# A change to a kernel

A Trainium2 kernel in raw Bass. Each change is traced through the code before it is run; then its result is given, and at the end why.

## The inputs

The reference program's inputs, by name, type and shape:

~~~text
x: float32 [8, 128, 256]
ctx_2048: float32 [8, 128, 256]
mask_1xSxS2_ff0: float32 [1, 128, 128]
L0_xattn_Wq: float32 [256, 2048]
L0_xattn_bq: float32 [2048]
L0_xattn_Wk: float32 [256, 512]
L0_xattn_bk: float32 [512]
L0_xattn_Wv: float32 [256, 512]
L0_xattn_bv: float32 [512]
L0_xattn_Wo: float32 [2048, 256]
L0_xattn_qn_w: float32 [128]
L0_xattn_kn_w: float32 [128]
L0_ffn_gate_weight: float32 [32, 256]
L0_ffn_gate_up_proj: float32 [32, 192, 256]
L0_ffn_down_proj: float32 [32, 256, 96]
L1_xattn_wq: float32 [256, 256]
L1_xattn_bq: float32 [256]
L1_xattn_wkv: float32 [512, 256]
L1_xattn_bkv: float32 [512]
L1_xattn_wp: float32 [256, 256]
L1_xattn_bp: float32 [256]
L1_ffn_gate_w: float32 [1024, 256]
L1_ffn_gate_b: float32 [1024]
L1_ffn_val_w: float32 [1024, 256]
L1_ffn_val_b: float32 [1024]
L1_ffn_out_w: float32 [256, 1024]
L1_ffn_out_b: float32 [256]
~~~

## The kernel

This version passes the check below. Parts that the changes do not touch are left out, as marked.

~~~python
from contextlib import ExitStack
import concourse.bass as bass
from concourse import mybir
P = 128
BANK = 512
F32 = mybir.dt.float32
F32R = mybir.dt.float32r
BF16 = mybir.dt.bfloat16
ALU = mybir.AluOpType
ACT = mybir.ActivationFunctionType
AX_X = mybir.AxisListType.X
B, S, D = 8, 128, 256
T = B * S
KC = D // P
NH0, NKV0, HD0 = 16, 4, 128
GH = NH0 // NKV0
NE, TOPK, INTER = 32, 8, 96
MT = NE * INTER // P
THRESHOLD = 0.8
NH1 = 16
# ... lines 21 to 26 stand in the diff
WA_SLOTS = NKV0 - 1
WM = 2 * KC * P + D
BQ, BP, BG, BV, BO = (slice(a, a + n) for a, n in (
    (0, D), (D, D), (2 * D, HIDDEN), (2 * D + HIDDEN, HIDDEN), (2 * D + 2 * HIDDEN, D)))
LAST_PHASE = 4
# ... lines 32 to 35 left out
    def sb(self, name, shape, dt=F32):
        return self.ctx.enter_context(self.nc.sbuf_tensor(name, shape, dt))
# ... lines 38 to 46 left out
def cols(t, at, n):
    return bass.ds(t * n + at, n)
def constants_and_first_norm(nc, io, k):
    with ExitStack() as ctx:
        m = Mem(nc, ctx)
        bank = banks(k)
        stats = m.sb("a_stats", [P, B, 6])
        mv = m.sb("a_mv", [P, B, 2])
        rstd = m.sb("a_rstd", [P, B])
        vpe = m.sb("a_vpe", [P, B])
# ... lines 57 to 60 left out
        zeroed, half, ident_done, hm_steps = (m.sem(f"a_{n}") for n in ("zeroed", "half", "ident", "hm"))
# ... lines 62 to 65 left out
        def _(sp):
            sp.dma_start(k.x_res[:, :, :], io["x"].rearrange("b p d -> p b d")).then_inc(s_x, 16)
# ... lines 68 to 74 left out
        def _(pool):
            nc.gpsimd.memset(k.ident[:, :], 0.0).then_inc(zeroed, 1)
            nc.gpsimd.memset(k.neg_half[:, :], -0.5).then_inc(half, 1)
# ... lines 78 to 80 left out
            nc.gpsimd.affine_select(out=k.ident[:, :], in_=k.ident[:, :], compare_op=ALU.not_equal, fill=1.0,
# ... lines 82 to 89 left out
            nc.gpsimd.tensor_scalar(vpe[:, :], mv[:, :, 1], 1e-5, None, ALU.add).then_inc(vpe_done, 1)
            pool.wait_ge(vpe_done, 1)
            pool.wait_ge(half, 1)
            nc.gpsimd.tensor_tensor(rstd[:, :], vpe[:, :], k.neg_half[:, 0:B], ALU.pow).then_inc(rstd_done, 1)
        @block.vector
        def _(dve):
            dve.wait_ge(s_x, 16)
            for t in range(B):
                nc.vector.bn_stats(stats[:, t, :], k.x_res[:, t, :]).then_inc(stats_done, 1)
            for t in range(B):
                dve.wait_ge(stats_done, t + 1)
                nc.vector.bn_aggr(mv[:, t, :], stats[:, t, :]).then_inc(mv_done, 1)
            dve.wait_ge(rstd_done, 1)
            for t in range(B):
                nc.vector.tensor_scalar(xn[:, t, :], k.x_res[:, t, :], mv[:, t, 0:1], rstd[:, t:t + 1],
                                        ALU.subtract, ALU.mult).then_inc(xn_done, 1)
        @block.tensor
        def _(pe):
            pe.wait_ge(ident_done, 1)
            for t in range(B):
                pe.wait_ge(xn_done, t + 1)
                for c in range(KC):
                    last = nc.tensor.transpose(bank[t][:, c * P:(c + 1) * P], xn[:, t, c * P:(c + 1) * P], k.ident[:, :])
                last.then_inc(xt_done, 1)
        @block.scalar
        def _(act):
            act.dma_start(k.norm_w[:, :], io["norm_w"]).then_inc(k.norm_w_loaded, 16)
            act.dma_start(k.mask[:, :], io["mask"][0]).then_inc(k.mask_loaded, 16)
            for t in range(B):
                act.wait_ge(xt_done, t + 1)
                nc.scalar.activation(k.xn_t[:, :, t * P:(t + 1) * P], bank[t][:, 0:D].rearrange("p (c n) -> p c n", c=KC), ACT.Copy)
def layer0_attention(nc, io, k):
    with ExitStack() as ctx:
# ... lines 123 to 145 left out
        ahead = ("qkv_ready", "pt_ready", "ol_ready", "scores_read", "y_added", "exp_done", "sq_done", "qt_ready",
                 "kt_ready", "q_turned", "k_turned", "pv_done", "wo_done", "p_turned", "probn_done", "kn_done",
                 "v_ready", "ssum_done", "rnorm_done")
        plain = ("pt_high", "v_high", "slot_hi", "slot_lo", "proj_done", "sume_done", "scores_done", "nmax_done", "rinv_done", "oh_ready")
        s = {n: m.sem(f"b_{n}") for n in ahead + plain}
# ... lines 151 to 154 left out
        def done(eng, name, n):
            eng.wait_ge(s[name], n + (2 if name in ahead else 1))
        def freed(eng, name, n):
            eng.wait_ge(s[name], n + 1)
        def start_ahead(eng, *names):
            for name in names:
                eng.sem_inc(s[name], 1)
# ... lines 162 to 165 left out
        def program(eng, step, before=None, split=None):
            if before:
                before(0)
            if split:
                split(0)
            for b in (-1, 0):
                for g in range(NKV0):
                    if split and b == -1 and g < NKV0 - 1:
                        split(g + 1)
                    step(b, g)
            with eng.Fori(1, B - 2) as b:
                for g in range(NKV0):
                    step(b, g)
            for b, steps in ((B - 2, NKV0), (B - 1, NKV0), (B, 2)):
                for g in range(steps):
                    step(b, g)
# ... lines 182 to 188 left out
        def _(pe):
# ... lines 190 to 197 left out
            def turn_probs(b, g, n):
                done(pe, "probn_done", n)
                freed(pe, "pt_ready", n)
                for r in range(GH):
                    last = nc.tensor.transpose(ps_pt[:, r * P:(r + 1) * P], probn[:, r * P:(r + 1) * P], k.ident[:, :])
# ... lines 203 to 210 left out
            def out_proj(b, g, n):
# ... lines 212 to 215 left out
                if g == 0:
                    freed(pe, "y_added", b)
# ... lines 218 to 241 left out
            def turn_q(b, g, n):
                done(pe, "qkv_ready", n)
                freed(pe, "qt_ready", n)
                for r in range(GH):
                    last = nc.tensor.transpose(ps_qt[:, r * P:(r + 1) * P], qkv[:, g % 2, r * P:(r + 1) * P], k.ident[:, :])
                last.then_inc(s["q_turned"], 1)
            def turn_k(b, g, n):
                done(pe, "kn_done", n)
                freed(pe, "kt_ready", n)
                nc.tensor.transpose(ps_kt[:, 0:P], kn[:, :], k.ident[:, :]).then_inc(s["k_turned"], 1)
            def step(b, g):
# ... lines 253 to 260 left out
            program(pe, step)
        @block.vector
        def _(dve):
# ... lines 264 to 269 left out
            def masked_scores(b, g, n):
# ... lines 271 to 273 left out
                for r in range(GH):
                    last = nc.vector.scalar_tensor_tensor(sc[:, r * P:(r + 1) * P], ps_s[:, r * P:(r + 1) * P],
                                                          rnorm[:, g, r:r + 1], k.mask[:, :], ALU.mult, ALU.add)
# ... lines 277 to 299 left out
            def add_out(b, g, n):
                if g == NKV0 - 1:
                    done(dve, "wo_done", n)
                    x_b = k.x_res[:, bass.ds(b, 1), :].rearrange("p o d -> p (o d)")
                    nc.vector.tensor_tensor(x_b, x_b, ps_y[:, 0:D], ALU.add).then_inc(s["y_added"], 1)
            def add_bias(b, g, n):
# ... lines 306 to 313 left out
                nc.vector.tensor_tensor(qkv[:, g % 2, 0:4 * P], ps_q[:, :], bias[:, 0:4 * P], ALU.add)
                nc.vector.tensor_tensor(qkv[:, g % 2, 4 * P:6 * P], ps_kv[:, 0:2 * P], bias[:, 4 * P:6 * P],
                                        ALU.add).then_inc(s["qkv_ready"], 1)
            def sum_squares(b, g, n):
                done(dve, "sq_done", n)
                freed(dve, "rnorm_done", n)
                nc.vector.tensor_reduce(ssum[:, :], sq[:, :].rearrange("p (r e) -> p r e", r=5), AX_X,
                                        ALU.add).then_inc(s["ssum_done"], 1)
            def step(b, g):
# ... lines 323 to 336 left out
            start_ahead(dve, "v_ready", "qkv_ready", "pt_ready", "ol_ready", "scores_read", "y_added", "ssum_done")
            dve.wait_ge(k.norm_w_loaded, 16)
            nc.vector.scalar_tensor_tensor(k.key_scale[:, :], k.norm_w[:, 0:1], float(HD0) ** 0.5, k.norm_w[:, 1:2],
                                           ALU.mult, ALU.mult).then_inc(scaled, 1)
            dve.wait_ge(k.mask_loaded, 16)
            program(dve, step, low_parts, split)
        @block.scalar
        def _(act):
            def high_parts(b):
                if type(b) is not int or 0 < b < B:
                    act.wait_ge(s["proj_done"], b * NKV0)
                if type(b) is not int or b < B:
                    nc.scalar.activation(xh[:, :, :], k.xn_t[:, :, cols(b, 0, P)], ACT.Copy)
                    nc.scalar.activation(ch[:, :, :], k.ctx_t[:, :, cols(b, 0, P)], ACT.Copy).then_inc(s["slot_hi"], 1)
            def high_part_of_probs(b, g, n):
                done(act, "p_turned", n)
                freed(act, "pv_done", n)
                nc.scalar.activation(pth[:, :], ps_pt[:, :], ACT.Copy).then_inc(s["pt_high"], 1)
            def exps(b, g, n):
                done(act, "nmax_done", n)
                freed(act, "probn_done", n)
                for r in range(GH):
                    last = nc.scalar.activation(prob[:, r * P:(r + 1) * P], sc[:, r * P:(r + 1) * P], ACT.Exp,
                                                bias=nmax[:, r:r + 1], accum_out=rsum[:, r:r + 1])
                last.then_inc(s["exp_done"], 1)
            def high_part_of_out(b, g, n):
# ... lines 363 to 365 left out
                nc.scalar.activation(oh[:, g % 2, :], ps_o[:, :], ACT.Copy).then_inc(s["oh_ready"], 1)
# ... lines 367 to 370 left out
            def keep_q(b, g, n):
                done(act, "q_turned", n)
                nc.scalar.activation(qt[:, g, :], ps_qt[:, :], ACT.Copy).then_inc(s["qt_ready"], 1)
            def keep_k(b, g, n):
                done(act, "k_turned", n)
                nc.scalar.activation(kt[:, g, :], ps_kt[:, 0:P], ACT.Copy, scale=k.key_scale[:, 0:1]).then_inc(s["kt_ready"], 1)
            def keep_v(b, g, n):
                if type(b) is not int or b > 0:
                    done(act, "pv_done", n - NKV0)
                nc.scalar.activation(vh[:, g, :], qkv[:, g % 2, 5 * P:6 * P], ACT.Copy).then_inc(s["v_high"], 1)
            def step(b, g):
# ... lines 382 to 390 left out
            def split(g):
                act.wait_ge(k.wa_loaded[g % WA_SLOTS], 16 * (g // WA_SLOTS + 1))
                for part, sem in ((PROJ, proj_hi), (OUT, out_hi)):
                    nc.scalar.activation(k.wa_hi[:, g, part], k.wa_raw[:, g % WA_SLOTS, part], ACT.Copy).then_inc(sem, 1)
# ... lines 395 to 397 left out
            program(act, step, high_parts, split)
        @block.gpsimd
        def _(pool):
            def inverse_norms(b, g, n):
                done(pool, "ssum_done", n)
                nc.gpsimd.tensor_tensor(sume[:, :], ssum[:, :], k.eps_a[:, :], ALU.add).then_inc(s["sume_done"], 1)
                done(pool, "sume_done", n)
                nc.gpsimd.tensor_tensor(rnorm[:, g, :], sume[:, :], k.neg_half[:, 0:5], ALU.pow).then_inc(s["rnorm_done"], 1)
                done(pool, "rnorm_done", n)
                freed(pool, "k_turned", n)
                nc.gpsimd.tensor_tensor(kn[:, :], qkv[:, g % 2, 4 * P:5 * P], rnorm[:, g, 4:5].broadcast_to([P, P]),
                                        ALU.mult).then_inc(s["kn_done"], 1)
            def normed_probs(b, g, n):
                done(pool, "rinv_done", n)
                freed(pool, "p_turned", n)
                nc.gpsimd.tensor_tensor(probn[:, :].rearrange("p (r e) -> p r e", r=GH),
                                        prob[:, :].rearrange("p (r e) -> p r e", r=GH),
                                        rinv[:, :].rearrange("p (r o) -> p r o", o=1).broadcast_to([P, GH, P]),
                                        ALU.mult).then_inc(s["probn_done"], 1)
            def step(b, g):
# ... lines 418 to 424 left out
            program(pool, step, split=split)
def router_and_layer1_keys(nc, io, k):
    with ExitStack() as ctx:
# ... lines 428 to 445 left out
        stats = m.sb("c_stats", [P, B, 6])
        mv = m.sb("c_mv", [P, B, 2])
        vpe = m.sb("c_vpe", [P, B])
# ... lines 449 to 471 left out
        names = ("gw_loaded", "gw_hi", "gw_lo", "stats", "mv", "vpe", "rstd", "xn_ready", "x_turned", "x_hi", "x_lo",
# ... lines 473 to 498 left out
        def _(pool):
            pool.wait_ge(s["mv"], B)
            nc.gpsimd.tensor_scalar(vpe[:, :], mv[:, :, 1], 1e-5, None, ALU.add).then_inc(s["vpe"], 1)
            pool.wait_ge(s["vpe"], 1)
            nc.gpsimd.tensor_tensor(rstd[:, :], vpe[:, :], k.neg_half[:, 0:B], ALU.pow).then_inc(s["rstd"], 1)
# ... lines 504 to 514 left out
        def _(dve):
            for t in range(B):
                nc.vector.bn_stats(stats[:, t, :], k.x_res[:, t, :]).then_inc(s["stats"], 1)
            for t in range(B):
                dve.wait_ge(s["stats"], t + 1)
                nc.vector.bn_aggr(mv[:, t, :], stats[:, t, :]).then_inc(s["mv"], 1)
# ... lines 521 to 526 left out
            nc.vector.tensor_scalar(scale[:, :], amax[:, :], 1.0 / 127.0, 1e-8, ALU.mult, ALU.max).then_inc(s["row_scales"], 1)
            dve.wait_ge(s["rstd"], 1)
            for t in range(B):
                nc.vector.tensor_scalar(xn[:, t, :], k.x_res[:, t, :], mv[:, t, 0:1], rstd[:, t:t + 1],
                                        ALU.subtract, ALU.mult).then_inc(s["xn_ready"], 1)
# ... lines 532 to 542 left out
            nc.vector.tensor_reduce(wsum[:, 2:3], k.wf[:, 2, :], AX_X, ALU.add, apply_absolute_value=True).then_inc(s["sums"], 1)
# ... lines 544 to 555 left out
            nc.vector.tensor_tensor(logit[:, :, :], logits, by_token(nmax[:, :], NE), ALU.add).then_inc(s["probs"], 1)
            dve.wait_ge(s["exps"], 1)
            chained(nc.vector.tensor_reduce(esum[:, :], ex[:, :, :], AX_X, ALU.add))
            chained(nc.vector.reciprocal(einv[:, :], esum[:, :]))
            chained(nc.vector.tensor_tensor(prob[:, :, 0:NE], ex[:, :, :], by_token(einv[:, :], NE), ALU.mult))
# ... lines 561 to 563 left out
            chained(nc.vector.tensor_reduce(tsum[:, 0, :], top[:, :, :], AX_X, ALU.add))
            chained(nc.vector.tensor_scalar(tsum[:, 0, :], tsum[:, 0, :], 1e-12, None, ALU.max))
            chained(nc.vector.reciprocal(tinv[:, 0, :], tsum[:, 0, :]))
            chained(nc.vector.tensor_tensor(cum[:, :, :], top[:, :, :], by_token(tinv[:, 0, :], TOPK), ALU.mult))
            for j in range(1, TOPK):
                chained(nc.vector.tensor_tensor(cum[:, :, j], cum[:, :, j - 1], cum[:, :, j], ALU.add))
# ... lines 570 to 572 left out
            chained(nc.vector.scalar_tensor_tensor(kept[:, :, 1:], cum[:, :, 0:TOPK - 1], THRESHOLD, top[:, :, 1:],
                                                   ALU.is_lt, ALU.mult))
            nc.vector.tensor_tensor(find[:, :, 1:], kept[:, :, 1:], left[:, :, 1:], ALU.add)
            chained(nc.vector.tensor_reduce(tsum[:, 1, :], kept[:, :, :], AX_X, ALU.add))
# ... lines 577 to 582 left out
            chained(nc.vector.tensor_tensor(sel[:, :, :], sel[:, :, :], prob[:, :, 0:NE], ALU.mult))
            nc.vector.tensor_tensor(comb[:, :, :], sel[:, :, :], by_token(tinv[:, 1, :], NE), ALU.mult).then_inc(s["comb_ready"], 1)
# ... lines 585 to 587 left out
            chained(nc.vector.tensor_scalar(k.gamma[:, :], ps_logit_t[0][:, 0:3], 1.0 / (D * HIDDEN), 1e-5, ALU.mult, ALU.max))
            nc.vector.reciprocal(k.ginv[:, :], k.gamma[:, :])
        @block.scalar
        def _(act):
            act.wait_ge(s["gw_loaded"], 16)
            nc.scalar.activation(gw_hi[:, :, :], gw[:, :, :], ACT.Copy).then_inc(s["gw_hi"], 1)
            nc.scalar.activation(ctx_hi[:, :, :], k.ctx_t[:, :, :], ACT.Copy).then_inc(s["kv_hi"], 1)
            act.wait_ge(s["wkv_loaded"], 16)
            nc.scalar.activation(wkv_hi[:, :, :], wkv[:, :, :], ACT.Copy).then_inc(s["kv_hi"], 1)
            for t in range(B):
                act.wait_ge(s["x_turned"], t + 1)
                nc.scalar.activation(k.xn_hi[:, :, t * P:(t + 1) * P], bank[t][:, 0:D].rearrange("p (c n) -> p c n", c=KC),
                                     ACT.Copy).then_inc(s["x_hi"], 1)
# ... lines 601 to 605 left out
            nc.scalar.activation(logit_t[:, T // 2:], ps_logit_t[1][0:NE, :], ACT.Copy).then_inc(s["logits_t_kept"], 1)
            act.wait_ge(k.w_loaded[0], 16)
            nc.scalar.activation(k.w_hi[:, 0, :], k.raw[:, 0, :], ACT.Copy).then_inc(s["w_hi"], 1)
            act.wait_ge(s["probs"], 1)
            nc.scalar.activation(ex[:, :, :], logit[:, :, :], ACT.Exp).then_inc(s["exps"], 1)
            act.wait_ge(s["row_scales"], 3)
            for r in range(2 * KC):
                last = nc.scalar.activation(wqp[:, r, :], wqp[:, r, :], ACT.Copy, bias=RND, scale=inv[:, r:r + 1])
# ... lines 614 to 620 left out
            for n in range(4, 8):
                act.wait_ge(s["side_made"], n + 1)
                nc.scalar.activation(k.v1[:, 2 * (n - 4):2 * (n - 3), :], side[n % 3][:, :].rearrange("p (b d) -> p b d", b=2),
                                     ACT.Copy).then_inc(s["side_kept"], 1)
            act.wait_ge(s["comb_turned"], 1)
            nc.scalar.activation(comb_t[:, T // 2:], ps_comb[1][0:NE, :], ACT.Copy).then_inc(s["comb_kept"], 1)
            for n in range(8, 10):
                act.wait_ge(s["side_made"], n + 1)
                nc.scalar.activation(k.wqp_t[:, n - 8, :, :], side[n % 3][:, :].rearrange("p (c n) -> p c n", c=KC),
                                     ACT.Copy, bias=-RND).then_inc(s["side_kept"], 1)
            act.wait_ge(s["side_made"], 11)
            nc.scalar.activation(k.scale_qp[:, :], side[10 % 3][:, :], ACT.Copy).then_inc(s["side_kept"], 1)
        @block.tensor
        def _(pe):
            for t in range(B):
                pe.wait_ge(s["xn_ready"], t + 1)
                for c in range(KC):
                    last = nc.tensor.transpose(bank[t][:, c * P:(c + 1) * P], xn[:, t, c * P:(c + 1) * P], k.ident[:, :])
# ... lines 639 to 650 left out
            for t in range(B):
                last = nc.tensor.transpose(ps_logit[:, t * NE:(t + 1) * NE], logit_t[:, t * P:(t + 1) * P], k.ident[0:NE, 0:NE])
# ... lines 653 to 683 left out
            for t in range(B):
                last = nc.tensor.transpose(ps_comb[t // 4][0:NE, t % 4 * P:(t % 4 + 1) * P], comb[:, t, :], k.ident[:, :])
            last.then_inc(s["comb_turned"], 1)
            pe.wait_ge(s["clipped"], 1)
            for n in range(8, 10):
                ps = side_free(n)
                for r in range(KC):
                    for c in range(KC):
                        last = nc.tensor.transpose(ps[:, c * D + r * P:c * D + (r + 1) * P],
                                                   rounded[:, (n - 8) * KC + r, c * P:(c + 1) * P], k.ident[:, :])
                last.then_inc(s["side_made"], 1)
            ps = side_free(10)
            pe.wait_ge(s["scale_cols"], 1)
# ... lines 697 to 702 stand in the diff
        ps_g, ps_u = banks(k, 0, 2), banks(k, 2, 2)
        acc = banks(k, 4, 4)
        HALF = T // 2
        raw, w_hi, w_lo, w_loaded = k.raw, k.w_hi, k.w_lo, k.w_loaded
        weight = m.sb("d_weight", [P, 3, T])
        silu = m.sb("d_silu", [P, 2, HALF])
        gu = m.sb("d_gu", [P, 2, HALF])
        h = m.sb("d_h", [P, 2, HALF])
# ... lines 711 to 719 stand in the diff
        SEGMENTS = [(j, max(q * INTER, j * P) - j * P, min((q + 1) * INTER, (j + 1) * P) - j * P, q)
                    for j in range(3) for q in range(4) if q * INTER < (j + 1) * P and (q + 1) * INTER > j * P]
        def done(eng, name, n):
            eng.wait_ge(s[name], n + (2 if name in ahead else 1))
        def freed(eng, name, n):
            if type(n) is not int or n >= 2:
                eng.wait_ge(s[name], n)
        def stage(i, u, lag, work):
            i, u = (i, u - lag) if u >= lag else (i - 1, u - lag + 6)
            if type(i) is not int or 0 <= i < MT // 3:
                work(i, u // 2, u % 2, i * 6 + u)
        def program(eng, step):
            for u in range(6):
                step(0, u)
            with eng.Fori(1, MT // 3 - 1) as i:
                for u in range(6):
                    step(i, u)
            for i, steps in ((MT // 3 - 1, 6), (MT // 3, 2)):
                for u in range(steps):
                    step(i, u)
        def next_tile(i, u, work):
            j = u // 2 + 1
            if u % 2 == 0 and not (type(i) is int and i * 3 + j >= MT):
# ... lines 743 to 746 left out
        def _(sp):
            def load(i, j):
                if type(i) is not int:
                    sp.wait_ge(s["lo_done"], i * 3 + (j - 1))
                    sp.dma_start(raw[:, j, :], io["wm"][bass.ds(i * 3 + j, 1)].rearrange("o p n -> p (o n)")
                                 ).then_inc(w_loaded[j], 16)
                    sp.wait_ge(s["h_done"], i * 6 + (2 * j - 3))
                for jj, a, b, q in SEGMENTS:
                    if jj == j:
                        sp.dma_start(weight[a:b, j, :], k.comb_dram[bass.ds(i * 4 + q, 1), :].broadcast_to([b - a, T])
# ... lines 757 to 760 left out
            with sp.Fori(1, MT // 3) as i:
# ... lines 762 to 764 left out
        def _(pe):
            def gate_up(i, j, half, n):
# ... lines 767 to 769 left out
                for ps, at in ((ps_g[half], 0), (ps_u[half], KC * P)):
                    for c in range(KC):
                        hi, lo = (w[:, j, at + c * P:at + (c + 1) * P] for w in (w_hi, w_lo))
                        x_hi, x_lo = (x[:, c, half * HALF:(half + 1) * HALF] for x in (k.xn_hi, k.xn_lo))
# ... lines 774 to 776 left out
                last.then_inc(s["gate_up_done"], 1)
            def down(i, j, half, n):
                done(pe, "h_lo_done", n)
                first = type(i) is int and i == 0 and j == 0
                for c in range(KC):
                    hi, lo = (w[:, j, 2 * KC * P + c * P:2 * KC * P + (c + 1) * P] for w in (w_hi, w_lo))
                    out = acc[2 * c + half]
                    nc.tensor.matmul(out[:, :], hi, h_hi[:, half, :], start=first, stop=False, skip_group_check=True)
                    nc.tensor.matmul(out[:, :], hi, h_lo[:, half, :], start=False, stop=False, skip_group_check=True)
                    last = nc.tensor.matmul(out[:, :], lo, h_hi[:, half, :], start=False, stop=True, skip_group_check=True)
                last.then_inc(s["down_done"], 1)
            def step(i, u):
                stage(i, u, 0, gate_up)
# ... lines 790 to 797 stand in the diff
                for c in range(KC):
                    last = nc.tensor.transpose(ps[:, c * P:(c + 1) * P], y_t[:, c, t * P:(t + 1) * P], k.ident[:, :])
                last.then_inc(s["y_turned"], 1)
        @block.scalar
        def _(act):
            def hi_part(i, j):
                act.wait_ge(w_loaded[j], i * 16 + 16)
                if type(i) is not int or i > 0:
                    act.wait_ge(s["down_done"], i * 6 + (2 * j - 3))
                nc.scalar.activation(w_hi[:, j, :], raw[:, j, :], ACT.Copy).then_inc(s["hi_done"], 1)
            def silus(i, j, half, n):
                done(act, "gate_up_done", n)
                freed(act, "gu_done", n)
                nc.scalar.activation(silu[:, half, :], ps_g[half][:, :], ACT.Silu).then_inc(s["silu_done"], 1)
            def h_high(i, j, half, n):
                done(act, "h_done", n)
                freed(act, "down_done", n)
                nc.scalar.activation(h_hi[:, half, :], h[:, half, :], ACT.Copy).then_inc(s["h_hi_done"], 1)
            def step(i, u):
# ... lines 817 to 819 left out
                if type(i) is int and i == 0:
                    nc.scalar.activation(piece(k.wf, u), piece(k.wf, u), ACT.Copy, bias=RND, scale=k.ginv[:, u // 2:u // 2 + 1]
                                         ).then_inc(s["piece_rounded"], 1)
                    if u >= 1:
                        integers(u - 1)
            def integers(n):
                act.wait_ge(s["piece_clipped"], n + 1)
                nc.scalar.activation(piece(k.w_ffn, n), piece(k.wf, n), ACT.Copy, bias=-RND)
# ... lines 828 to 835 stand in the diff
            def lo_part(i, j):
                dve.wait_ge(s["hi_done"], i * 3 + (j + 1))
                nc.vector.tensor_tensor(w_lo[:, j, :], raw[:, j, :], w_hi[:, j, :].bitcast(F32),
                                        ALU.subtract).then_inc(s["lo_done"], 1)
            def gate_times_up(i, j, half, n):
                done(dve, "silu_done", n)
                freed(dve, "h_done", n)
                nc.vector.tensor_tensor(gu[:, half, :], silu[:, half, :], ps_u[half][:, :], ALU.mult).then_inc(s["gu_done"], 1)
            def h_low(i, j, half, n):
                done(dve, "h_hi_done", n)
                nc.vector.tensor_tensor(h_lo[:, half, :], h[:, half, :], h_hi[:, half, :].bitcast(F32),
                                        ALU.subtract).then_inc(s["h_lo_done"], 1)
            def step(i, u):
# ... lines 849 to 851 left out
                if type(i) is int and i == 0:
                    dve.wait_ge(s["piece_rounded"], u + 1)
                    nc.vector.tensor_scalar(piece(k.wf, u), piece(k.wf, u), RND + 1.0, RND - 1.0, ALU.min, ALU.max
                                            ).then_inc(s["piece_clipped"], 1)
            dve.sem_inc(s["gu_done"], 1)
# ... lines 857 to 869 stand in the diff
                done(pool, "gu_done", n)
                if half == 0:
                    pool.wait_ge(weight_loaded[j], i * 32 + 32)
# ... lines 873 to 880 stand in the diff
        QH = NH1 // 4
        VW = P // QH
        FH = HIDDEN // 2
        ps_s = banks(k, 0, 2)
        (ps_t,) = banks(k, 2, 1)
# ... lines 886 to 893 left out
        nmax = m.sb("f_nmax", [P, NH1])
        prob = m.sb("f_prob", [P, NH1, P])
        prob_t = m.sb("f_prob_t", [P, NH1, P])
        sinv = m.sb("f_sinv", [P, NH1])
        o = m.sb("f_o", [P, D])
# ... lines 899 to 919 stand in the diff
        norm = {n: m.sb(f"f_xn{n}", [P, D]) for n in (3, 4)}
        width = {3: D, 4: D, "o": D, "h": HIDDEN}
        rnd = {n: m.sb(f"f_rnd_{n}", [P, w]) for n, w in width.items()}
        scale = {n: m.sb(f"f_scale_{n}", [P, 1]) for n in width}
        amax = {n: m.sb(f"f_amax_{n}", [P, 1]) for n in (3, 4, "o", "h")}
# ... lines 925 to 928 left out
        gate = m.sb("f_gate", [P, HIDDEN])
        tanh = m.sb("f_tanh", [P, HIDDEN])
        product = m.sb("f_gate_val", [P, HIDDEN])
        half_bv = m.sb("f_half_bv", [P, HIDDEN])
        val = m.sb("f_val", [P, HIDDEN])
# ... lines 934 to 940 stand in the diff
        names += [f"{what}_{n}" for n in (3, 4, "o", "h") for what in ("amax", "scale", "inv", "raw", "rnd")]
        for n, count in (("scores", 4), ("nmax", 4), ("exps", 4), ("quarter", 4), ("quarter_kept", 4), ("pv", 4), ("keys", 2),
                         ("mm_gate", 2), ("mm_val", 2), ("gate", 2), ("val", 2), ("tanh", 2), ("product", 2), ("h", 2), ("h_turned", 2),
                         ("h_kept", 2)):
            names += [f"{n}{j}" for j in range(count)]
        s = {n: m.sem(f"f_{n}") for n in names}
        block = ctx.enter_context(nc.Block())
        ahead = ("h_kept1", "x_done", "h_turned1", "ffn_out", "h_raw", "rnd_h")
        def done(eng, name, b):
            if type(b) is not int or 0 <= b < B:
                eng.wait_ge(s[name], b + (2 if name in ahead else 1))
# ... lines 952 to 960 stand in the diff
                step(b)
        def heads_of(ps):
            return ps[:, :].rearrange("p (h d) -> p h d", h=NH1)
        def x_of(b):
            return k.x_res[:, bass.ds(b, 1), :].rearrange("p o d -> p (o d)")
        def turn(src, n):
            for c in range(n):
                last = nc.tensor.transpose(ps_turn[:, c * P:(c + 1) * P], src[:, c * P:(c + 1) * P], k.ident[:, :])
            return last
        @block.tensor
        def _(pe):
# ... lines 972 to 981 left out
            def turn_probs(b, j):
                done(pe, f"exps{j}", b)
                done(pe, f"quarter_kept{(j + 3) % 4}", b if j >= 1 else b - 1)
                for r in range(QH):
                    last = nc.tensor.transpose(ps_t[:, r * P:(r + 1) * P], prob[:, QH * j + r, :], k.ident[:, :])
# ... lines 987 to 996 left out
            def turn_back(b):
                done(pe, "o_t_kept", b)
                for j in range(4):
                    last = nc.tensor.transpose(ps_o[:, j * P:(j + 1) * P], o_t[:, j * P:(j + 1) * P], k.ident[:, :])
# ... lines 1001 to 1011 left out
            def turn_q(b):
                bank_free(("q_scaled", b), ("x_done", b - 5))
                for c in range(KC):
                    last = nc.tensor.transpose(ps_m[:, c * P:(c + 1) * P], q0[:, c * P:(c + 1) * P], k.ident[:, :])
# ... lines 1016 to 1054 left out
            def step(b):
# ... lines 1056 to 1081 left out
            program(pe, step)
        @block.vector
        def _(dve):
# ... lines 1085 to 1095 left out
            def scale_of(b, n):
                done(dve, f"amax_{n}", b)
                if n in (4, "h"):
                    steps = (1e-5, 1.0 / 127.0, ALU.max, ALU.mult)
                else:
                    steps = (1.0 / 127.0, 1e-8, ALU.mult, ALU.max)
                nc.vector.tensor_scalar(scale[n][:, :], amax[n][:, :], *steps).then_inc(s[f"scale_{n}"], 1)
                if n == 3:
                    nc.vector.tensor_scalar(scale3[:, bass.ds(b, 1)], amax[n][:, :], *steps).then_inc(s["scale3_kept"], 1)
# ... lines 1105 to 1109 left out
            def over_scale(b, n):
                src = {3: norm[3], 4: norm[4], "o": o}[n]
                done(dve, f"inv_{n}", b)
                nc.vector.tensor_scalar(raw_rnd[n][:, :], src[:, :], inv[n][:, 0:1], RND, ALU.mult, ALU.add).then_inc(s[f"raw_{n}"], 1)
# ... lines 1114 to 1119 left out
            def units(b):
                for j in range(2):
                    last = nc.vector.tensor_tensor(unit[:, j, bass.ds(b, 1)], scale[4][:, :], gamma[:, j:j + 1], ALU.mult)
                last.then_inc(s["units"], 1)
            def unit_of_h(b):
                nc.vector.tensor_tensor(h_unit[:, :], scale["h"][:, :], k.gamma[:, 2:3], ALU.mult).then_inc(s["h_unit"], 1)
# ... lines 1126 to 1128 left out
            def normed_o(b):
                done(dve, "sinv", b)
                nc.vector.tensor_tensor(o[:, :].rearrange("p (h d) -> p h d", h=NH1), heads_of(ps_o)[:, :, 0:HD1],
                                        sinv[:, :].rearrange("p (h o) -> p h o", o=1).broadcast_to([P, NH1, HD1]),
                                        ALU.mult).then_inc(s["o"], 1)
            def add_out(b):
                done(dve, "out", b)
                nc.vector.scalar_tensor_tensor(y[:, :], ps_m, scale["o"][:, :], k.scale_qp[:, D:2 * D],
                                               ALU.mult, ALU.mult).then_inc(s["out_read"], 1)
# ... lines 1138 to 1141 left out
                nc.vector.tensor_tensor(xs[:, :], x_of(b), y[:, :], ALU.add).then_inc(s["added"], 1)
            def stats_of_x4(b):
                done(dve, "added", b)
                nc.vector.tensor_copy(seen[:, 0:1], xs[:, 0:1])
                nc.vector.bn_stats(stats4[:, :], xs[:, :]).then_inc(s["stats4"], 1)
            def mean_of_x4(b):
                done(dve, "stats4", b)
                done(dve, "nmr4", b - 1)
                nc.vector.tensor_copy(seen[:, :], stats4[:, :])
                nc.vector.bn_aggr(mv4[:, :], stats4[:, :]).then_inc(s["mv4"], 1)
            def biased(b, name, half):
# ... lines 1153 to 1158 left out
                nc.vector.scalar_tensor_tensor(to[:, half * FH:(half + 1) * FH], ps[:, :], unit[:, j, bass.ds(b, 1)],
                                               bias[:, half * FH:(half + 1) * FH],
                                               ALU.mult, ALU.add).then_inc(s[f"{name}{half}"], 1)
            def hidden(b, half):
# ... lines 1163 to 1166 left out
                nc.vector.scalar_tensor_tensor(h[:, at], tanh[:, at], 1.0, product[:, at], ALU.add, ALU.mult
                                               ).then_inc(s[f"h{half}"], 1)
            def finish(b):
# ... lines 1170 to 1172 left out
                nc.vector.scalar_tensor_tensor(x_of(b), ps_m, h_unit[:, 0:1], x_of(b), ALU.mult, ALU.add).then_inc(s["x_done"], 1)
            def step(b):
# ... lines 1175 to 1207 left out
                stage(b - 1, invert_scale, "o")
                stage(b + 1, maxima, 0)
                stage(b - 1, over_scale, "o")
                stage(b - 1, between, "o")
            nc.vector.tensor_scalar(half_bv[:, :], k.bias1[:, BV], 0.5, None, ALU.mult)
# ... lines 1213 to 1226 stand in the diff
                done(act, f"nmax{j}", b)
                done(act, f"quarter{j}", b - 1)
                for r in range(QH):
                    i = QH * j + r
                    last = nc.scalar.activation(prob[:, i, :], ps_s[j % 2][:, r * P:(r + 1) * P], ACT.Exp, bias=nmax[:, i:i + 1])
                last.then_inc(s[f"exps{j}"], 1)
            def keep_quarter(b, j):
                done(act, f"quarter{j}", b)
                done(act, f"pv{j}", b - 1)
                nc.scalar.activation(prob_t[:, QH * j:QH * (j + 1), :], ps_t[:, :].rearrange("p (r e) -> p r e", r=QH),
                                     ACT.Copy).then_inc(s[f"quarter_kept{j}"], 1)
            def scale_q(b):
# ... lines 1239 to 1241 left out
                nc.scalar.activation(q0[:, :], ps_m, ACT.Copy, scale=scale3[:, bass.ds(b, 1)]).then_inc(s["q_scaled"], 1)
# ... lines 1243 to 1249 left out
            def keep_o_t(b):
                done(act, "pv3", b)
                done(act, "o_back", b - 1)
                nc.scalar.activation(o_t[:, :], ps_o[:, :], ACT.Copy).then_inc(s["o_t_kept"], 1)
            def keep_x(b, name, to):
                done(act, f"{name}_turned", b)
                nc.scalar.activation(to[:, :, cols(b, 0, P)], ps_turn[:, 0:D].rearrange("p (c n) -> p c n", c=KC), ACT.Copy,
                                     bias=-RND).then_inc(s[f"{name}_kept"], 1)
            def keep_o(b):
                done(act, "o_turned", b)
                done(act, "out", b - 1)
                nc.scalar.activation(oi_t[:, :, :], ps_turn[:, 0:D].rearrange("p (c n) -> p c n", c=KC), ACT.Copy,
                                     bias=-RND).then_inc(s["o_kept"], 1)
            def keep_h(b, j):
                done(act, f"h_turned{j}", b)
                done(act, "ffn_out", b - 1)
                nc.scalar.activation(hi_t[:, j * FH:(j + 1) * FH], ps_turn[:, :], ACT.Copy,
                                     bias=-RND).then_inc(s[f"h_kept{j}"], 1)
            def norm_x(b, n, src, rstd, nmr):
                if n == 4:
                    done(act, "added", b)
                    done(act, "nmr4", b)
# ... lines 1272 to 1278 stand in the diff
                done(act, "inv_h", b)
                done(act, "rnd_h", b - 1)
                nc.scalar.activation(raw_rnd["h"][:, :], h[:, :], ACT.Copy, bias=RND, scale=inv["h"][:, 0:1]).then_inc(s["h_raw"], 1)
            def tanhs(b, half):
                done(act, f"gate{half}", b)
# ... lines 1284 to 1286 left out
            def step(b):
# ... lines 1288 to 1302 left out
                stage(b - 2, keep_x, "x4", x4_t)
                stage(b, keep_quarter, 1)
                stage(b, exps, 3)
                stage(b + 2, keep_x, "x3", x3_t)
                stage(b - 3, over_scale_h)
# ... lines 1308 to 1315 stand in the diff
                done(pool, f"scores{2 * c + 1}", b - 1)
                keys = k.k1_t[:, c, cols(b, 0, P)].rearrange("p (o e) -> p o e", o=1).broadcast_to([P, HC, P])
                mask = k.head_mask[:, :].rearrange("p (h o) -> p h o", o=1).broadcast_to([P, HC, P])
                nc.gpsimd.tensor_tensor(kd[:, c, :, :], keys, mask, ALU.mult).then_inc(s[f"keys{c}"], 1)
            def spread_values(b):
                done(pool, "pv3", b - 1)
                heads = lambda a: a.rearrange("p (h d) -> p h d", h=NH1)
                v_b = k.v1[:, bass.ds(b, 1), :].rearrange("p o (h d) -> p (o h) d", h=NH1)
                nc.gpsimd.tensor_tensor(v_now[:, :, 0:HD1], v_b, heads(k.bv[:, :]), ALU.add).then_inc(s["v_now"], 1)
            def add_bias3(b):
                done(pool, "xn3", b)
                nc.gpsimd.tensor_tensor(x_of(b), x_of(b), k.bias1[:, BP], ALU.add).then_inc(s["bias3"], 1)
            def add_bias4(b):
                done(pool, "added", b)
# ... lines 1330 to 1337 stand in the diff
                done(pool, "rstd4", b)
                done(pool, "neg_mean4", b)
                nc.gpsimd.tensor_tensor(nmr4[:, :], neg_mean4[:, :], rstd4[:, :], ALU.mult).then_inc(s["nmr4"], 1)
            def times(b, half):
                done(pool, f"gate{half}", b)
# ... lines 1343 to 1345 left out
                nc.gpsimd.tensor_tensor(product[:, at], gate[:, at], val[:, at], ALU.mult).then_inc(s[f"product{half}"], 1)
            def step(b):
                stage(b, spread_keys, 1)
                stage(b - 2, invert_std)
                stage(b - 3, times, 0)
                stage(b - 2, add_bias4)
                stage(b + 1, add_bias3)
# ... lines 1353 to 1372 stand in the diff
                done(sp, "x_done", b)
                sp.dma_start(out[bass.ds(b, 1)].rearrange("o p d -> p (o d)"), x_of(b)).then_inc(s["stored"], 16)
            sp.wait_ge(s["stored"], 16 * B)
def store_result(nc, io, k, out):
    with ExitStack() as ctx:
# ... lines 1378 to 1381 left out
        def _(sp):
            sp.dma_start(out.rearrange("b p d -> p b d"), k.x_res[:, :, :]).then_inc(stored, 16)
# ... lines 1384 to 1386 left out
def build(nc, io, out):
    with ExitStack() as ctx:
# ... lines 1389 to 1392 left out
        k.x_res = m.sb("x_res", [P, B, D])
        k.xn_t = m.sb("xn_t", [P, KC, T])
        k.ctx_t = m.sb("ctx_t", [P, KC, T])
        k.ident = m.sb("ident", [P, P])
        k.neg_half = m.sb("neg_half", [P, 16])
# ... lines 1398 to 1410 left out
        if LAST_PHASE >= 2:
# ... lines 1412 to 1415 left out
            k.wqp_t = m.sb("wqp_t", [P, 2, KC, D], BF16)
            k.scale_qp = m.sb("scale_qp", [P, 2 * D])
            k.bias1 = m.sb("bias1", [P, 3 * D + 2 * HIDDEN])
            k.w_ffn = m.sb("w_ffn", [P, 3, KC * HIDDEN], BF16)
# ... lines 1420 to 1425 stand in the diff
                k.ginv = a.sb("ginv", [P, 3])
                k.comb_t = a.sb("comb_t", [NE, T])
                k.raw = a.sb("wm_raw", [P, 3, WM])
                k.w_hi = a.sb("wm_hi", [P, 3, WM], F32R)
                k.w_lo = a.sb("wm_lo", [P, 3, WM], F32R)
# ... lines 1431 to 1439 left out
def lay_out(i):
# ... lines 1441 to 1452 left out
    inner = [w.reshape(MT, P, KC, P).transpose(0, 3, 2, 1).reshape(MT, P, KC * P) for w in (gu[:, :INTER], gu[:, INTER:])]
    inner.append(down.transpose(0, 2, 1).reshape(MT, P, D))
# ... lines 1455 to 1484 left out
~~~

## The check

Each version is built for the chip and then run in the instruction-level simulator with its race detector on. The run must end, and the outputs must be finite and agree with the reference within bounds. A version can fail by a data race, a semaphore race, a deadlock, NaN or inf, wrong values, a read of memory that it has not written, or a refusal by the build. The simulator fills memory that was never written with NaN and refuses most reads of bytes that still belong to an earlier tile.

## Change 1, to the kernel above

~~~diff
--- before.py
+++ after.py
@@ -21,6 +21,7 @@
 HD1 = D // NH1
 HC = P // HD1
 HIDDEN = 4 * D
+FIRST = 2
 RND = 12582912.0
 WA = KC * GH * HD0 + KC * 2 * HD0 + GH * D
 WQ_AT, WKV_AT, WO_AT = 0, KC * GH * HD0, KC * GH * HD0 + KC * 2 * HD0
@@ -697,6 +698,13 @@
             for r in range(2 * KC):
                 last = nc.tensor.matmul(ps[:, r * P:(r + 1) * P], scale_cols[:, r, :], k.ident[:, :], start=True, stop=True)
             last.then_inc(s["side_made"], 1)
+def invert_stds(nc, pool, made, k, a, b):
+    nc.gpsimd.tensor_tensor(k.vpe3[:, a:b], k.mv3[:, a:b, 1], k.eps3[:, a:b], ALU.add).then_inc(made, 1)
+    nc.gpsimd.tensor_tensor(k.neg_mean3[:, a:b], k.mv3[:, a:b, 0], k.minus_one[:, a:b], ALU.mult).then_inc(made, 1)
+    pool.wait_ge(made, 1)
+    nc.gpsimd.tensor_tensor(k.rstd3[:, a:b], k.vpe3[:, a:b], k.neg_half[:, a:b], ALU.pow).then_inc(made, 1)
+    pool.wait_ge(made, 3)
+    nc.gpsimd.tensor_tensor(k.nmr3[:, a:b], k.neg_mean3[:, a:b], k.rstd3[:, a:b], ALU.mult).then_inc(made, 1)
 def experts(nc, io, k):
     with ExitStack() as ctx:
         m = Mem(nc, ctx)
@@ -711,9 +719,10 @@
         h_hi = m.sb("d_h_hi", [P, 2, HALF], F32R)
         h_lo = m.sb("d_h_lo", [P, 2, HALF], F32R)
         y_t = m.sb("d_y_t", [P, KC, T])
+        stats = m.sb("d_stats", [P, FIRST, 6])
         ahead = ("gu_done", "h_done", "down_done", "lo_done", "h_lo_done")
         plain = ("gate_up_done", "silu_done", "h_hi_done", "hi_done", "acc_kept", "y_turned", "y_added",
-                 "piece_rounded", "piece_clipped")
+                 "piece_rounded", "piece_clipped", "stats", "mv", "std", "constants")
         s = {n: m.sem(f"d_{n}") for n in ahead + plain}
         weight_loaded = [m.sem(f"d_weight_loaded{j}") for j in range(3)]
         block = ctx.enter_context(nc.Block())
@@ -790,8 +799,9 @@
                 stage(i, u, 2, down)
             pe.sem_inc(s["down_done"], 1)
             program(pe, step)
-            pe.wait_ge(s["acc_kept"], 4)
-            for t in range(B):
+            for t in range(B):
+                if t % 4 == 0:
+                    pe.wait_ge(s["acc_kept"], t // 2 + 2)
                 if t >= 4:
                     pe.wait_ge(s["y_added"], t - 3)
                 ps = (ps_g + ps_u)[t % 4]
@@ -828,8 +838,9 @@
             act.sem_inc(s["hi_done"], 1)
             program(act, step)
             integers(5)
-            done(act, "down_done", 2 * MT - 1)
-            for n in (2, 3):
+            for half in range(2):
+                done(act, "down_done", 2 * MT - 2 + half)
+                n = 2 + half
                 nc.scalar.activation(y_t[:, n // 2, n % 2 * HALF:(n % 2 + 1) * HALF], acc[n][:, :], ACT.Copy).then_inc(s["acc_kept"], 1)
         @block.vector
         def _(dve):
@@ -857,13 +868,19 @@
             dve.sem_inc(s["lo_done"], 2)
             dve.sem_inc(s["h_lo_done"], 1)
             program(dve, step)
-            done(dve, "down_done", 2 * MT - 1)
-            for n in (0, 1):
-                nc.vector.tensor_copy(y_t[:, n // 2, n % 2 * HALF:(n % 2 + 1) * HALF], acc[n][:, :]).then_inc(s["acc_kept"], 1)
+            for half in range(2):
+                done(dve, "down_done", 2 * MT - 2 + half)
+                nc.vector.tensor_copy(y_t[:, 0, half * HALF:(half + 1) * HALF], acc[half][:, :]).then_inc(s["acc_kept"], 1)
             for t in range(B):
                 dve.wait_ge(s["y_turned"], t + 1)
                 nc.vector.tensor_tensor(k.x_res[:, t, :], k.x_res[:, t, :], (ps_g + ps_u)[t % 4][:, 0:D],
                                         ALU.add).then_inc(s["y_added"], 1)
+                if 1 <= t <= FIRST:
+                    dve.wait_ge(s["y_added"], t)
+                    nc.vector.bn_stats(stats[:, t - 1, :], k.x_res[:, t - 1, :]).then_inc(s["stats"], 1)
+                if 2 <= t <= FIRST + 1:
+                    dve.wait_ge(s["stats"], t - 1)
+                    nc.vector.bn_aggr(k.mv3[:, t - 2, :], stats[:, t - 2, :]).then_inc(s["mv"], 1)
         @block.gpsimd
         def _(pool):
             def weigh(i, j, half, n):
@@ -873,8 +890,13 @@
                 freed(pool, "h_lo_done", n)
                 nc.gpsimd.tensor_tensor(h[:, half, :], gu[:, half, :], weight[:, j, half * HALF:(half + 1) * HALF],
                                         ALU.mult).then_inc(s["h_done"], 1)
+            nc.gpsimd.memset(k.eps3[:, :], 1e-5).then_inc(s["constants"], 1)
+            nc.gpsimd.memset(k.minus_one[:, :], -1.0).then_inc(s["constants"], 1)
             pool.sem_inc(s["h_done"], 1)
             program(pool, lambda i, u: stage(i, u, 0, weigh))
+            pool.wait_ge(s["constants"], 2)
+            pool.wait_ge(s["mv"], FIRST)
+            invert_stds(nc, pool, s["std"], k, 0, FIRST)
 def layer1(nc, io, k, out):
     with ExitStack() as ctx:
         m = Mem(nc, ctx)
@@ -899,21 +921,15 @@
         oi_t = m.sb("f_oi_t", [P, KC, P], BF16)
         y = m.sb("f_y", [P, D])
         stats = m.sb("f_stats", [P, B, 6])
-        mv3 = m.sb("f_mv3", [P, B, 2])
         stats4 = m.sb("f_stats4", [P, 6])
         mv4 = m.sb("f_mv4", [P, 2])
-        vpe = m.sb("f_vpe", [P, B])
-        rstd3 = m.sb("f_rstd3", [P, B])
         vpe4 = m.sb("f_vpe4", [P, 1])
         rstd4 = m.sb("f_rstd4", [P, 1])
-        eps = m.sb("f_eps", [P, B])
         scale3 = m.sb("f_scale3", [P, B])
         xs = m.sb("f_xs", [P, D])
         seen = m.sb("f_seen", [P, 6])
-        minus_one = m.sb("f_minus_one", [P, B])
-        neg_mean3 = m.sb("f_neg_mean3", [P, B])
+        seen_act = m.sb("f_seen_act", [P, 1])
         neg_mean4 = m.sb("f_neg_mean4", [P, 1])
-        nmr3 = m.sb("f_nmr3", [P, B])
         nmr4 = m.sb("f_nmr4", [P, 1])
         unit = m.sb("f_unit", [P, 2, B])
         gamma = m.sb("f_gamma", [P, 2])
@@ -934,7 +950,7 @@
         h = m.sb("f_h", [P, HIDDEN])
         h_unit = m.sb("f_h_unit", [P, 1])
         hi_t = m.sb("f_hi_t", [P, HIDDEN], BF16)
-        names = ["halved", "all_stats", "all_mv", "eps_set", "all_vpe", "all_rstd", "all_neg_mean", "all_nmr", "neg_mean4", "nmr4",
+        names = ["halved", "later_stats", "later_mv", "later_std", "neg_mean4", "nmr4",
                  "q_proj", "q_scaled", "q_turned", "q_kept", "v_now", "o_t_kept", "o_back", "sinv", "o", "o_turned", "o_kept", "out", "out_read", "added", "xn3", "x3_turned", "x3_kept", "bias3",
                  "scale3_kept", "stats4", "mv4", "vpe4", "rstd4", "xn4", "x4_turned", "x4_kept", "bias4", "units", "h_raw",
                  "h_unit", "ffn_out", "x_done", "stored"]
@@ -952,9 +968,11 @@
         def stage(b, work, *args):
             if type(b) is not int or 0 <= b < B:
                 work(b, *args)
-        def program(eng, step):
+        def program(eng, step, early=None, early_after=0):
             for b in range(-2, 4):
                 step(b)
+                if early and b == early_after - 2:
+                    early()
             with eng.Fori(4, B - 2) as b:
                 step(b)
             for b in range(B - 2, B + 4):
@@ -1213,14 +1231,15 @@
             nc.vector.tensor_copy(gamma[:, 0:1], k.gamma[:, 0:1])
             nc.vector.tensor_scalar(gamma[:, 1:2], k.gamma[:, 1:2], 0.5, None, ALU.mult).then_inc(s["halved"], 1)
             dve.wait_ge(s["halved"], 1)
-            for t in range(B):
-                nc.vector.bn_stats(stats[:, t, :], k.x_res[:, t, :]).then_inc(s["all_stats"], 1)
-            for t in range(B):
-                dve.wait_ge(s["all_stats"], t + 1)
-                nc.vector.bn_aggr(mv3[:, t, :], stats[:, t, :]).then_inc(s["all_mv"], 1)
+            def later_stats():
+                for t in range(FIRST, B):
+                    nc.vector.bn_stats(stats[:, t, :], k.x_res[:, t, :]).then_inc(s["later_stats"], 1)
+                for t in range(FIRST, B):
+                    dve.wait_ge(s["later_stats"], t - FIRST + 1)
+                    nc.vector.bn_aggr(k.mv3[:, t, :], stats[:, t, :]).then_inc(s["later_mv"], 1)
             dve.sem_inc(s["x_done"], 1)
             dve.sem_inc(s["rnd_h"], 1)
-            program(dve, step)
+            program(dve, step, later_stats)
         @block.scalar
         def _(act):
             def exps(b, j):
@@ -1272,7 +1291,7 @@
                 done(act, f"raw_{n}", b - 1)
                 nc.scalar.activation(norm[n][:, :], src, ACT.Identity, bias=nmr, scale=rstd).then_inc(s[f"xn{n}"], 1)
             def norm_x3(b):
-                norm_x(b, 3, x_of(b), rstd3[:, bass.ds(b, 1)], nmr3[:, bass.ds(b, 1)])
+                norm_x(b, 3, x_of(b), k.rstd3[:, bass.ds(b, 1)], k.nmr3[:, bass.ds(b, 1)])
             def norm_x4(b):
                 norm_x(b, 4, xs[:, :], rstd4[:, 0:1], nmr4[:, 0:1])
             def over_scale_h(b):
@@ -1308,8 +1327,8 @@
                 stage(b - 1, keep_o)
             act.sem_inc(s["h_kept1"], 1)
             act.sem_inc(s["h_raw"], 1)
-            act.wait_ge(s["all_nmr"], 1)
-            program(act, step)
+            nc.scalar.activation(seen_act[:, :], k.ident[:, 0:1], ACT.Exp)
+            program(act, step, lambda: act.wait_ge(s["later_std"], 4), 1)
         @block.gpsimd
         def _(pool):
             def spread_keys(b, c):
@@ -1330,8 +1349,8 @@
                 nc.gpsimd.tensor_tensor(x_of(b), xs[:, :], k.bias1[:, BO], ALU.add).then_inc(s["bias4"], 1)
             def invert_std(b):
                 done(pool, "mv4", b)
-                nc.gpsimd.tensor_tensor(vpe4[:, :], mv4[:, 1:2], eps[:, 0:1], ALU.add).then_inc(s["vpe4"], 1)
-                nc.gpsimd.tensor_tensor(neg_mean4[:, :], mv4[:, 0:1], minus_one[:, 0:1], ALU.mult).then_inc(s["neg_mean4"], 1)
+                nc.gpsimd.tensor_tensor(vpe4[:, :], mv4[:, 1:2], k.eps3[:, 0:1], ALU.add).then_inc(s["vpe4"], 1)
+                nc.gpsimd.tensor_tensor(neg_mean4[:, :], mv4[:, 0:1], k.minus_one[:, 0:1], ALU.mult).then_inc(s["neg_mean4"], 1)
                 done(pool, "vpe4", b)
                 done(pool, "xn4", b - 1)
                 nc.gpsimd.tensor_tensor(rstd4[:, :], vpe4[:, :], k.neg_half[:, 0:1], ALU.pow).then_inc(s["rstd4"], 1)
@@ -1353,20 +1372,9 @@
                 stage(b + 1, spread_keys, 0)
                 stage(b, spread_values)
                 stage(b - 3, times, 1)
-            nc.gpsimd.memset(eps[:, :], 1e-5).then_inc(s["eps_set"], 1)
-            nc.gpsimd.memset(minus_one[:, :], -1.0).then_inc(s["eps_set"], 1)
             nc.gpsimd.memset(v_now[:, :, HD1 + 1:], 0.0)
             nc.gpsimd.memset(v_now[:, :, HD1:HD1 + 1], 1.0)
-            pool.wait_ge(s["all_mv"], B)
-            pool.wait_ge(s["eps_set"], 2)
-            nc.gpsimd.tensor_tensor(vpe[:, :], mv3[:, :, 1], eps[:, :], ALU.add).then_inc(s["all_vpe"], 1)
-            pool.wait_ge(s["all_vpe"], 1)
-            nc.gpsimd.tensor_tensor(neg_mean3[:, :], mv3[:, :, 0], minus_one[:, :], ALU.mult).then_inc(s["all_neg_mean"], 1)
-            nc.gpsimd.tensor_tensor(rstd3[:, :], vpe[:, :], k.neg_half[:, 0:B], ALU.pow).then_inc(s["all_rstd"], 1)
-            pool.wait_ge(s["all_rstd"], 1)
-            pool.wait_ge(s["all_neg_mean"], 1)
-            nc.gpsimd.tensor_tensor(nmr3[:, :], neg_mean3[:, :], rstd3[:, :], ALU.mult).then_inc(s["all_nmr"], 1)
-            program(pool, step)
+            program(pool, step, lambda: (pool.wait_ge(s["later_mv"], B - FIRST), invert_stds(nc, pool, s["later_std"], k, FIRST, B)), 1)
         @block.sync
         def _(sp):
             with sp.Fori(0, B) as b:
@@ -1420,6 +1428,13 @@
             k.gamma = m.sb("gamma", [P, 3])
             k.bq = m.sb("bq", [P, KC])
             k.wq_scale = m.sb("wq_scale", [P, KC])
+            k.mv3 = m.sb("mv3", [P, B, 2])
+            k.vpe3 = m.sb("vpe3", [P, B])
+            k.rstd3 = m.sb("rstd3", [P, B])
+            k.neg_mean3 = m.sb("neg_mean3", [P, B])
+            k.nmr3 = m.sb("nmr3", [P, B])
+            k.eps3 = m.sb("eps3", [P, B])
+            k.minus_one = m.sb("minus_one", [P, B])
             with ExitStack() as ffn0:
                 a = Mem(nc, ffn0)
                 k.wf = a.sb("wf", [P, 3, KC * HIDDEN])
~~~

### Trace

1. The diff, hunk by hunk.
 - `FIRST = 2` is a new constant.
 - `invert_stds` is a new Pool helper over `k.vpe3`, `k.neg_mean3`, `k.rstd3`, `k.nmr3`, with one semaphore `made`.
 - `experts` gains `d_stats` [P,2,6] and semaphores `stats`, `mv`, `std`, `constants`.
 - PE in `experts`: the single wait `acc_kept >= 4` becomes waits at t=0 and t=4.
 - ACT and DVE in `experts`: the `acc` copies into `y_t` are split by half, each with its own `down_done` wait.
 - DVE also gains `bn_stats`/`bn_aggr` for batches 0 and 1. Pool gains two memsets and an `invert_stds` call.
 - `layer1`: tensors and semaphores move to `k` or vanish; `program` gets `early`.
 - DVE `later_stats`, an ACT wait on `later_std`, a Pool `invert_stds` for 2..7, and a new ACT `Exp` into `seen_act`.
 - `build`: seven small persistent tensors.

2. `invert_stds`. The Pool increments `made` to 1 (vpe3), 2 (neg_mean3), 3 (rstd3), 4 (nmr3). Can `wait_ge(made, 1)` be met by neg_mean3 instead of vpe3? Both come from the Pool queue. The Trainium skill's GPSIMD page says that each core takes instruction N+1 after its own share of N, and completion needs all eight cores, so N cannot complete after N+1. The 1 therefore means vpe3. `wait_ge(made, 3)` covers neg_mean3 and rstd3. Operands are SBUF float32, and `neg_half` has 16 columns against b at most 8. It closes.

3. The split of `down_done`. `down_done` is in `ahead`, so `done(..., 2*MT-2+half)` waits for 2*MT+half. PE gives 1 by `pe.sem_inc(s["down_done"], 1)` plus one per half tile. MT = 32*96/128 = 24. Half 0 waits for 48, meaning 47 downs, of which the last is n=46, half 0. Half 1 waits for 49, all 48 downs. `acc[2*c+half]` is bank 4+2c+half. At 48, PE may still write acc[1] and acc[3], while DVE reads acc[0] and ACT reads acc[2]. These are different banks, so no collision. It closes.

4. The new indices. DVE copies acc[0] and acc[1] to `y_t[:, 0, 0:512]` and `[512:1024]`. ACT copies n=2 and n=3 to `y_t[:, 1, 0:512]` and `[512:1024]`. Every byte of `y_t` is written once, as before.

5. The `acc_kept` waits. PE: `if t % 4 == 0: pe.wait_ge(s["acc_kept"], t // 2 + 2)`, so 2 at t=0 and 4 at t=4. Transposes for t=0 read `y_t[:, 0, 0:128]` (DVE, half 0) and `y_t[:, 1, 0:128]` (ACT, half 0). So the 2 must mean one increment from each engine. Which increments can make it 2? There are four: DVE half 0, DVE half 1, ACT half 0, ACT half 1, all on one semaphore. DVE's two are guarded only by `down_done >= 48` and `>= 49`.

6. Does anything make DVE half 1 follow ACT half 0? The last down needs `h_lo_done`, hence `h_hi_done` from ACT's `h_high`, so ACT has reached the end of its `program`. After that ACT still has `integers(5)` (a wait on `piece_clipped` and an activation) and then its own `down_done` wait. PE's last `down` waits only for `h_lo_done` and writes acc[1] and acc[3]; it waits for no `acc_kept`. DVE's second copy waits for `down_done` 49 and for nothing from ACT. Hence DVE may post both increments while ACT has posted none, and `acc_kept` = 2 is met with `y_t[:, 1, 0:512]` unwritten. Symmetrically ACT may post both first. The architecture page of the Trainium skill states that engines run in parallel and synchronise only through semaphores.

7. Does usual timing hide it? Between 48 and 49 PE runs six matmuls of 512 columns, so in a typical run both half 0 copies probably land first and values may come out right. That is timing, not an order: the wait remains one that different pairs of increments can meet. At t=4 the wait for 4 needs all increments, so it is sound. The former single wait for 4 was sound for the same reason.

8. DVE statistics in `experts`. t=0 adds only. t=1: `y_added >= 1`, `bn_stats` of batch 0. t=2: `y_added >= 2`, `bn_stats` of batch 1, then `stats >= 1` and `bn_aggr` into mv3[0]. t=3: `stats >= 2`, mv3[1]. t=4 to 7: nothing new. `y_added` and `stats` have DVE alone as incrementer, on a queue that the skill calls strict FIFO. Pool waits for `mv >= 2`, and `constants >= 2` for eps3 and minus_one. It closes.

9. The phase boundary. ACT in `layer1` reads rstd3[0:2] and nmr3[0:2] without a semaphore. The blocks' closing lines are not printed in the diff. The router's last `nc.vector.reciprocal(k.ginv[:, :], ...)` carries no increment while ACT in `experts` uses `scale=k.ginv`, which suggests that the end of a block orders phases; the verdict does not lean on it.

10. `layer1` early hooks. DVE runs `later_stats` after step -2, with 6 increments of `later_mv`. Pool waits for 6 after step -1 and then takes `later_std` to 4; ACT waits for 4 after step -1. Does ACT read rstd3[2] earlier? Steps start at -2, so batch 0 requires that the offset be at most +2; with +2, batch 2 falls in step 0, after the wait. Does `add_bias3` alter x_res[2] before its statistics? Pool runs it at `stage(b + 1, add_bias3)`, batch 2 in step 1, after the `later_mv` wait. No cycle appears: DVE's hook waits only on its own `later_stats`. `step` bodies are partly left out.

11. Small items. The `Exp` into `seen_act` reads `k.ident[:, 0:1]`, written in phase one, and nobody reads its output. `invert_std` uses `k.eps3` and `k.minus_one`, both memset in `experts` by Pool. The persistent growth is 64 + 6*32 = 256 bytes per partition, with `d_stats` 48 bytes, partly offset in `layer1`. No fault here.

12. Weighing. The one fault is `pe.wait_ge(s["acc_kept"], 2)` at t=0: two engines increment this semaphore, unordered with each other, and 2 can be reached without ACT's half 0. The consequence would be a data race on `y_t`, but the cause is a wait that different increments can meet, and that holds on every schedule as a property of the semaphore. The forecast is a semaphore race, with the data race on `y_t` as the second possibility.

Verdict before the run: it fails with a semaphore race (chance of passing: 8 in 100).

### Result

The version failed with a semaphore race.

~~~text
SemaphoreRace: DVE (I-3613) increments semaphore 204:d_acc_kept from 2 to 3 and is not ordered after PE (I-3233)'s wait for it >= 2, which can be met by Activation (I-3447) (incremented it to 2) and also by this update: on hardware the wait may pass after either.
~~~

## Trying a fix

Steps 5 and 6 found this: PE's wait is the one for `acc_kept` >= 2 at t=0, Activation (I-3447) made the 2, and DVE (I-3613) made the unordered 3. A repair must give each half its own count, which both engines complete.

~~~diff
--- before.py
+++ after.py
@@ -722,5 +722,5 @@
         stats = m.sb("d_stats", [P, FIRST, 6])
         ahead = ("gu_done", "h_done", "down_done", "lo_done", "h_lo_done")
-        plain = ("gate_up_done", "silu_done", "h_hi_done", "hi_done", "acc_kept", "y_turned", "y_added",
+        plain = ("gate_up_done", "silu_done", "h_hi_done", "hi_done", "acc_kept0", "acc_kept1", "y_turned", "y_added",
                  "piece_rounded", "piece_clipped", "stats", "mv", "std", "constants")
         s = {n: m.sem(f"d_{n}") for n in ahead + plain}
@@ -802,5 +802,5 @@
             for t in range(B):
                 if t % 4 == 0:
-                    pe.wait_ge(s["acc_kept"], t // 2 + 2)
+                    pe.wait_ge(s[f"acc_kept{t // 4}"], 2)
                 if t >= 4:
                     pe.wait_ge(s["y_added"], t - 3)
@@ -842,5 +842,5 @@
                 done(act, "down_done", 2 * MT - 2 + half)
                 n = 2 + half
-                nc.scalar.activation(y_t[:, n // 2, n % 2 * HALF:(n % 2 + 1) * HALF], acc[n][:, :], ACT.Copy).then_inc(s["acc_kept"], 1)
+                nc.scalar.activation(y_t[:, n // 2, n % 2 * HALF:(n % 2 + 1) * HALF], acc[n][:, :], ACT.Copy).then_inc(s[f"acc_kept{half}"], 1)
         @block.vector
         def _(dve):
@@ -871,5 +871,5 @@
             for half in range(2):
                 done(dve, "down_done", 2 * MT - 2 + half)
-                nc.vector.tensor_copy(y_t[:, 0, half * HALF:(half + 1) * HALF], acc[half][:, :]).then_inc(s["acc_kept"], 1)
+                nc.vector.tensor_copy(y_t[:, 0, half * HALF:(half + 1) * HALF], acc[half][:, :]).then_inc(s[f"acc_kept{half}"], 1)
             for t in range(B):
                 dve.wait_ge(s["y_turned"], t + 1)
~~~

Each of `acc_kept0` and `acc_kept1` gets exactly two increments, one from DVE and one from Activation, and PE waits for both, so no other update can meet either wait. The patch costs one more semaphore in `experts`, which is likely to fit. The larger risk is a fault that the stop in `experts` hid, above all in the early hooks of `layer1`, whose `step` bodies are partly left out. The printed orders there hold, so a pass is expected. Chance of passing: 84 in 100.

The patched version passed the check.

The run confirms that, with one count for each half, the message is gone and nothing behind it fails in the simulator; the patched version was not run on a chip. The patch cures the fault and keeps the wait at t=0 ahead of half 1, for one more semaphore. "A repair must give each half its own count" is too strong: one semaphore for each engine, waited on for 1 at t=0 and 2 at t=4, would also serve.

## Why change 1 failed

An increment that could meet a wait without being counted by it is safe when it is ordered after the wait, or after the increments that the wait counted. The rule follows from the wait for at least a count, and the message reports an update without such an order. Before the change, `pe.wait_ge(s["acc_kept"], 4)` protected these lines: it needed all four increments, so none was left to stand in for another.

A chip could be harmed: nothing orders ACT's half 0 before PE's first transposes of `y_t[:, 1, ...]`, and the Trainium skill has engines meet only through semaphores. Six matmuls between the halves probably hide it; the failing version was not run on a chip.

The trace in hindsight. The forecast of a semaphore race was right, and steps 5 and 6 decided it. Recounted: `2*MT` is 48, so the waits are 48 and 49; the persistent growth is 64 + 6*32 = 256 bytes.

Step 6's remark that ACT has reached the end of its `program` rests partly on left-out lines of ACT's `step`, and the verdict does not need it. Step 10's offset for `norm_x3` is not printed, but its bound of +2 follows from the printed `program`, whose first step is -2. Since the repair touches only `acc_kept` and the patched version passes, the doubts about the phase boundary and the early hooks close for the simulator only.

To carry over. When one wait for all increments from two engines is split into a lower threshold for a first part, check whether any other set of increments can reach that threshold without one that the first part needs. An increment left out of the count is safe when it is ordered after the wait or after the increments that the wait counted.
